# Pool-side construction of the partition index column and the bias high/low split, in the raw-Bass conditional-projection plus FP8-weight FFN kernel

A Trainium2 kernel in raw Bass, reviewed for correctness before it was run.

## The reference

~~~python
import numpy as np
import jax
import jax.numpy as jnp
def _softmax(x, axis=-1):
    return jax.nn.softmax(x, axis=axis)
def _gelu(x):
    return jax.nn.gelu(x, approximate=True)
def _silu(x):
    return jax.nn.silu(x)
def _sigmoid(x):
    return jax.nn.sigmoid(x)
def _layernorm(x, axis=-1, eps=1e-05):
    m = jnp.mean(x, axis=axis, keepdims=True)
    v = jnp.var(x, axis=axis, keepdims=True)
    return (x - m) / jnp.sqrt(v + eps)
def _scatter_add(tgt, idx, src, axis=0):
    return tgt.at[idx].add(src)
def _segment_sum(src, seg, n):
    return jax.ops.segment_sum(src, seg, n)
kernel_name = 'mk_adaln_ffn_d1_seqx_r8_cbd707'
def setup_inputs(seed: int=0):
    np.random.seed(seed)
    _w = jnp.asarray
    def _rec_inputs():
        import jax
        import jax.numpy as jnp
        _rk = jax.random.key(seed)
        x = -0.000125 + 0.9999 * jax.random.normal(jax.random.fold_in(_rk, 1), (32, 32, 256), jnp.float32)
        _lenS = 32 - jax.random.randint(jax.random.fold_in(_rk, 7), (32,), 0, max(1, 32 // 4) + 1, jnp.int32)
        _lenS2 = 32 - jax.random.randint(jax.random.fold_in(_rk, 8), (32,), 0, max(1, 32 // 4) + 1, jnp.int32)
        itok_B_0_7 = jax.random.randint(jax.random.fold_in(_rk, 11), (32,), 0, 8, jnp.int32)
        fside_8xS_0 = -0.00162727 + 0.0609077 * jax.random.normal(jax.random.fold_in(_rk, 12), (8, 32), jnp.float32)
        return (x, itok_B_0_7, fside_8xS_0)
    x, itok_B_0_7, fside_8xS_0 = _rec_inputs()
    def _L0_cond_setup():
        import jax, jax.numpy as jnp
        import numpy as np
        B, C, T = (64, 32, 256)
        D, N = (32, 8)
        key = jax.random.key(seed)
        k_x, k_s, k_w, k_b = jax.random.split(key, 4)
        scale = 1.0 / np.sqrt(C)
        x = jax.random.normal(k_x, (B, C, T), dtype=jnp.float32)
        subjects = jax.random.randint(k_s, (B,), 0, N, dtype=jnp.int64)
        weights = jax.random.normal(k_w, (N, C, D), dtype=jnp.float32) * scale
        bias = jax.random.normal(k_b, (N, D), dtype=jnp.float32) * scale
        return {'x': x, 'subjects': subjects, 'weights': weights, 'bias': bias}
    _L0_cond_all = _L0_cond_setup()
    _L0_cond_in = {k: v for k, v in _L0_cond_all.items() if k in ('weights',)}
    del _L0_cond_all
    def _L0_ffn_setup():
        import jax, jax.numpy as jnp
        import numpy as np
        B, S, H, I = (1, 64, 256, 768)
        def _quantized_matmul(x, w, scale):
            wq = w.astype(jnp.float8_e4m3fn).astype(x.dtype)
            y = jnp.einsum('bsi,io->bso', x, wq)
            return y * scale
        key = jax.random.key(seed)
        ks = jax.random.split(key, 7)
        return {'x': jax.random.normal(ks[0], (B, S, H), dtype=jnp.float32), 'gate_w': jax.random.normal(ks[1], (H, I), dtype=jnp.float32) * 0.02, 'up_w': jax.random.normal(ks[2], (H, I), dtype=jnp.float32) * 0.02, 'down_w': jax.random.normal(ks[3], (I, H), dtype=jnp.float32) * 0.02, 'gate_scale': jax.random.uniform(ks[4], (I,), dtype=jnp.float32, minval=0.5, maxval=1.5), 'up_scale': jax.random.uniform(ks[5], (I,), dtype=jnp.float32, minval=0.5, maxval=1.5), 'down_scale': jax.random.uniform(ks[6], (H,), dtype=jnp.float32, minval=0.5, maxval=1.5)}
    _L0_ffn_all = _L0_ffn_setup()
    _L0_ffn_in = {k: v for k, v in _L0_ffn_all.items() if k in ('gate_w', 'up_w', 'down_w', 'gate_scale', 'up_scale', 'down_scale')}
    del _L0_ffn_all
    return {'x': x, 'itok_B_0_7': itok_B_0_7, 'fside_8xS_0': fside_8xS_0, 'L0_cond_weights': _L0_cond_in['weights'], 'L0_ffn_gate_w': _L0_ffn_in['gate_w'], 'L0_ffn_up_w': _L0_ffn_in['up_w'], 'L0_ffn_down_w': _L0_ffn_in['down_w'], 'L0_ffn_gate_scale': _L0_ffn_in['gate_scale'], 'L0_ffn_up_scale': _L0_ffn_in['up_scale'], 'L0_ffn_down_scale': _L0_ffn_in['down_scale']}
def reference(x, itok_B_0_7, fside_8xS_0, L0_cond_weights, L0_ffn_gate_w, L0_ffn_up_w, L0_ffn_down_w, L0_ffn_gate_scale, L0_ffn_up_scale, L0_ffn_down_scale):
    import jax
    import jax.numpy as jnp
    def _L0_cond_ref(x, subjects, weights, bias):
        import jax, jax.numpy as jnp
        import numpy as np
        B, C, T = (64, 32, 256)
        D, N = (32, 8)
        w = weights[subjects]
        b = bias[subjects]
        out = jnp.einsum('bct,bcd->bdt', x, w)
        out = out + b[:, :, None]
        return out
    def _L0_ffn_ref(x, gate_w, up_w, down_w, gate_scale, up_scale, down_scale):
        import jax, jax.numpy as jnp
        import numpy as np
        B, S, H, I = (1, 64, 256, 768)
        def _quantized_matmul(x, w, scale):
            wq = w.astype(jnp.float8_e4m3fn).astype(x.dtype)
            y = jnp.einsum('bsi,io->bso', x, wq)
            return y * scale
        gate = jax.nn.silu(_quantized_matmul(x, gate_w, gate_scale))
        up = _quantized_matmul(x, up_w, up_scale)
        fuse = gate * up
        return _quantized_matmul(fuse, down_w, down_scale)
    x = x + _L0_ffn_ref(_L0_cond_ref(x, itok_B_0_7, L0_cond_weights, fside_8xS_0), L0_ffn_gate_w, L0_ffn_up_w, L0_ffn_down_w, L0_ffn_gate_scale, L0_ffn_up_scale, L0_ffn_down_scale)
    return x
_drawn_inputs = setup_inputs
def setup_inputs(seed=0):
    import zlib
    import numpy as np
    out = dict(_drawn_inputs(seed))
    spreads = {}
    factors = {'fside_8xS_0': 8.0,
     'L0_ffn_gate_scale': 5.005,
     'L0_ffn_up_scale': 5.915,
     'L0_ffn_down_scale': 5.704}
    for name, (base, spread) in spreads.items():
        noise = np.random.default_rng([zlib.crc32(name.encode()), seed]).standard_normal(out[name].shape)
        drawn = base * np.exp(spread * noise) if base else spread * noise
        out[name] = jnp.asarray(drawn.astype(out[name].dtype))
    for name, factor in factors.items():
        out[name] = (out[name] * factor).astype(out[name].dtype)
    return out
~~~

## The kernel before

This version failed with a data race:

~~~text
RaceCondition: Serialization hazard (Pool instruction with Q7 core 0 writing SBUF partitions 32-47 then Pool instruction with Q7 core 2 writing SBUF partitions 32-47): the earlier instruction is Pool instruction #7 and engine Pool is only synchronized with Pool instructions through #4 when the current instruction issues; two Q7 cores both reading, or both writing, the same 16 SBUF partitions at the same time can corrupt data and hang the Pool engine (seen on trn2 hardware). Make the Pool engine wait for the earlier instruction's completion before it issues the current one.
Earlier instruction:
I-187 :  PL Iota out=[dt.float32@iota_p_set+32:[[1, 32], [1, 1]]] pattern=[[0, 1]] base=0 channel_multiplier=1  update:S[iota_made]++1
Current instruction:
I-191 :  PL TensorCopy wait:S[const_ld]>=16 out=[dt.float32r@bias_r_set:[[32, 128], [1, 32]]] in=[dt.float32@const_in_set+256:[[300, 128], [1, 32]]]  update:S[bias_hi_made]++1
~~~

~~~python
from contextlib import ExitStack
import concourse.bass as bass
from concourse import mybir
ALU = mybir.AluOpType
ACT = mybir.ActivationFunctionType
BF16 = mybir.dt.bfloat16
F32 = mybir.dt.float32
F32R = mybir.dt.float32r
I32 = mybir.dt.int32
U32 = mybir.dt.uint32
P = 128
def adaln_ffn(
    nc: bass.Bass,
    x: bass.AP,
    subjects: bass.AP,
    consts: bass.AP,
    weights: bass.AP,
    down_scale: bass.AP,
    out: bass.AP,
):
    B, C, T = out.shape
    D = C
    N = 8
    J = P // C
    G = B // J
    KC = T // P
    IC = weights.shape[0]
    HALVES = 2
    TOK = B * D // HALVES
    GH = G // HALVES
    GU = 2 * KC * P
    WCOL = GU + T
    STEPS = IC * HALVES
    LAG = 2
    SLOTS = 4
    BITS = 3
    PAIRS = N // 2
    LAST = 2
    LO_ROW = 32
    WARM = (8, 2, 1, 1)
    STEP = [(i, n) for i in range(IC - 3) for n in range(HALVES)] + [(i, n) for n in range(HALVES)
                                                                     for i in range(IC - 3, IC)]
    HALF_DONE = [max(s for s, (_, m) in enumerate(STEP) if m == n) for n in range(HALVES)]
    assert TOK == 512 and B * C == G * P and weights.shape[2] == WCOL
    EXPONENT = 0x7F800000
    LEAST = 2.0 ** -6
    BELOW = 1.0 - 2.0 ** -15
    SHIFT = 2.0 ** (23 - 3)
    BIAS = N * D
    SCALES = BIAS + D
    CONSTS = SCALES + 2 * IC
    FLAT = G
    out_rows = out.rearrange("(g j) c t -> (j c) g t", j=J)
    with ExitStack() as ctx:
        def sb(name, shape, dt=F32):
            return ctx.enter_context(nc.sbuf_tensor(name, shape, dt))
        def ps(name, shape):
            return ctx.enter_context(nc.psum_tensor(name, shape, F32))
        def sem(name):
            return ctx.enter_context(nc.semaphore(name))
        x_sb = sb("x_sb", [P, G, T])
        subj_i = sb("subj_i", [P, G + B], I32)
        const_in = sb("const_in", [P, CONSTS])
        cond_rep = const_in[:, 0:BIAS].rearrange("p (q e d) -> p q e d", e=2, d=D)
        bias_in = const_in[:, BIAS:BIAS + D]
        scale_col = const_in[:, SCALES:CONSTS]
        down_sc = sb("down_sc", [P, T])
        w_in = sb("w_in", [P, IC, WCOL])
        w_big = sb("w_big", [P, IC, WCOL])
        w_q = sb("w_q", [P, IC, WCOL], F32R)
        bit_of = sb("bit_of", [P, BITS], I32)
        iota_p = sb("iota_p", [P, 1])
        big_least = sb("big_least", [P, 1])
        warm = sb("warm", [P, P], BF16)
        ones_f = sb("ones_f", [P, P])
        ones_r = sb("ones_r", [P, P], F32R)
        pick_b = sb("pick_b", [P, B])
        cond_bd = sb("cond_bd", [P, G, P])
        bits_sb = sb("bits_sb", [P, BITS - 1, G], I32)
        bias_r = sb("bias_r", [P, D], F32R)
        bias_tok = sb("bias_tok", [P, B, D], F32R)
        h_hi = sb("h_hi", [P, HALVES, KC, TOK], F32R)
        h_lo = sb("h_lo", [P, HALVES, KC, TOK], F32R)
        silu = sb("silu", [P, 2, TOK])
        f_hi = sb("f_hi", [P, SLOTS, TOK], F32R)
        f_lo = sb("f_lo", [P, SLOTS, TOK], F32R)
        y_sc = sb("y_sc", [P, G, T])
        res = sb("res", [P, G, T])
        acc = ps("acc", [P, 4, 512])
        gu = ps("gu", [P, 2, 2, 512])
        warm_ps = gu[:, 0, 0]
        tree = [gu[:, 0, 1].rearrange("p (q g d) -> p q g d", g=GH, d=D),
                gu[:, 1, 0].rearrange("p (q g d) -> p q g d", g=GH, d=D)]
        bits = [gu[:, 1, 1, 0:G].bitcast(I32), bits_sb[:, 0], bits_sb[:, 1]]
        subj_in = sem("subj_in")
        const_ld = sem("const_ld")
        down_sc_ld = sem("down_sc_ld")
        x_ld = [sem(f"x_ld{n}") for n in range(HALVES)]
        w_ld = [sem(f"w_ld{i}") for i in range(IC)]
        warm_set = sem("warm_set")
        iota_made = sem("iota_made")
        ones_set = sem("ones_set")
        least_set = sem("least_set")
        bit_set = sem("bit_set")
        bd_zeroed = sem("bd_zeroed")
        bits_made = sem("bits_made")
        bias_pick_made = sem("bias_pick_made")
        tree_even = [sem(f"tree_even{n}") for n in range(HALVES)]
        tree_level = [sem(f"tree_level{n}") for n in range(HALVES)]
        cond_placed = [sem(f"cond_placed{n}") for n in range(HALVES)]
        bias_hi_made = sem("bias_hi_made")
        bias_lo_made = sem("bias_lo_made")
        bias_placed = sem("bias_placed")
        ones_made = sem("ones_made")
        h_made = sem("h_made")
        h_hi_made = sem("h_hi_made")
        h_lo_made = sem("h_lo_made")
        quant_power = sem("quant_power")
        quant_big = sem("quant_big")
        sum_dve = sem("sum_dve")
        sum_pool = sem("sum_pool")
        quant_dve = sem("quant_dve")
        quant_pool = sem("quant_pool")
        gate_made = sem("gate_made")
        up_made = sem("up_made")
        silu_made = sem("silu_made")
        fuse_made = sem("fuse_made")
        f_hi_made = sem("f_hi_made")
        f_lo_made = sem("f_lo_made")
        down_made = sem("down_made")
        y_made = sem("y_made")
        y_scaled = sem("y_scaled")
        res_dve = sem("res_dve")
        res_pool = sem("res_pool")
        stored = sem("stored")
        block = ctx.enter_context(nc.Block())
        GATE = KC * P
        BIGS = ((0, 0, GU), (1, 0, WCOL), (0, GU, WCOL)) + tuple((i, 0, WCOL) for i in range(2, IC))
        DVE_PIECES = ((0, 0, GATE), (0, GU, WCOL), (2, 0, WCOL), (1, GU, WCOL))
        POOL_PIECES = ((0, GATE, GU), (1, 0, GU)) + tuple((i, 0, WCOL) for i in range(3, IC))
        def big_count(i, lo):
            return 1 + [b for b, (t, l, h) in enumerate(BIGS) if t == i and l <= lo < h][0]
        def wait_quant(eng, i, lo):
            for pieces, done in ((DVE_PIECES, quant_dve), (POOL_PIECES, quant_pool)):
                for e, (t, l, h) in enumerate(pieces):
                    if t == i and l <= lo < h:
                        eng.wait_ge(done, e + 1)
        @block.sync
        def _(sp):
            def load_x(n):
                sp.dma_start(x_sb[:, n * GH:(n + 1) * GH], x[n]).then_inc(x_ld[n], 16)
            def load_w(i):
                sp.dma_start(w_in[:, i], weights[i]).then_inc(w_ld[i], 16)
            sp.dma_start(const_in[:], consts).then_inc(const_ld, 16)
            load_x(0)
            load_w(1)
            load_x(1)
            for i in range(2, IC):
                load_w(i)
            sp.dma_start(down_sc[:], down_scale.partition_broadcast(P)).then_inc(down_sc_ld, 16)
            for m0, m1, pool_tiles, dve_tiles in ((0, 2, 1, 1), (2, 4, 2, 2), (4, 5, 3, 2), (5, 7, 4, 3), (7, 8, 4, 4)):
                sp.wait_ge(res_pool, pool_tiles)
                sp.wait_ge(res_dve, dve_tiles)
                sp.dma_start(out_rows[:, m0:m1], res[:, m0:m1]).then_inc(stored, 16)
            sp.wait_ge(stored, 16 * 5)
        @block.scalar
        def _(act):
            act.dma_start(subj_i[:], subjects).then_inc(subj_in, 16)
            act.dma_start(w_in[:, 0], weights[0]).then_inc(w_ld[0], 16)
            def big(b):
                i, lo, hi = BIGS[b]
                act.wait_ge(quant_power, 1 + max(i, 0 if b == 0 else 1))
                nc.scalar.activation(w_big[:, i, lo:hi], w_big[:, i, lo:hi], ACT.Relu, bias=big_least[:],
                                     scale=BELOW * SHIFT).then_inc(quant_big, 1)
            nc.scalar.preload_act_table(ACT.Silu)
            act.wait_ge(const_ld, 16)
            nc.scalar.copy(tree[0][:, 2:PAIRS], cond_rep[:, 2:PAIRS, 0].unsqueeze(2).to_broadcast([P, 2, GH, D])
                           ).then_inc(tree_even[0], 1)
            nc.scalar.copy(tree[1], cond_rep[:, :, 0].unsqueeze(2).to_broadcast([P, PAIRS, GH, D])
                           ).then_inc(tree_even[1], 1)
            def place(n):
                groups = slice(n * GH, (n + 1) * GH)
                act.wait_ge(tree_level[n], BITS)
                for j in range(0, 2):
                    rows = slice(j * C, (j + 1) * C)
                    nc.scalar.copy(cond_bd[rows, groups, j * D:(j + 1) * D],
                                   tree[n][rows, 0]).then_inc(cond_placed[n], 1)
            def high_of_h(n, k):
                act.wait_ge(h_made, KC * n + k + 1)
                nc.scalar.copy(h_hi[:, n, k], acc[:, KC * n + k]).then_inc(h_hi_made, 1)
            act.wait_ge(bd_zeroed, 1)
            act.wait_ge(least_set, 1)
            place(0)
            big(0)
            high_of_h(0, 0)
            big(1)
            place(1)
            high_of_h(0, 1)
            big(2)
            high_of_h(1, 0)
            high_of_h(1, 1)
            def silu_of(s):
                act.wait_ge(gate_made, s + 1)
                if s >= 2:
                    act.wait_ge(fuse_made, s - 1)
                i = STEP[s][0]
                nc.scalar.activation(silu[:, s % 2], gu[:, s % 2, 0], ACT.Silu,
                                     scale=scale_col[:, i:i + 1]).then_inc(silu_made, 1)
            def round_of(s, cols, count):
                act.wait_ge(fuse_made, count)
                if s >= SLOTS:
                    act.wait_ge(down_made, s - SLOTS + 1)
                nc.scalar.copy(f_hi[:, s % SLOTS, cols], gu[:, s % 2, 1, cols]).then_inc(f_hi_made, 1)
            for s in range(STEPS):
                silu_of(s)
                if s < IC - 2:
                    big(s + 3)
                if s < STEPS - 1:
                    round_of(s, slice(0, TOK), s + 1)
            for q in range(LAST):
                round_of(STEPS - 1, slice(q * TOK // LAST, (q + 1) * TOK // LAST), STEPS + q)
        @block.gpsimd
        def _(pool):
            for r in range(0, P, LO_ROW):
                nc.gpsimd.iota(iota_p[r:r + LO_ROW], [[0, 1]], base=0, channel_multiplier=1,
                               allow_small_or_imprecise_dtypes=True).then_inc(iota_made, 1)
            pool.wait_ge(const_ld, 16)
            nc.gpsimd.tensor_copy(bias_r[:], bias_in).then_inc(bias_hi_made, 1)
            pool.wait_ge(bias_hi_made, 1)
            nc.gpsimd.tensor_tensor(bias_r[LO_ROW:2 * LO_ROW], bias_in[LO_ROW:2 * LO_ROW],
                                    bias_r[LO_ROW:2 * LO_ROW].bitcast(F32), ALU.subtract).then_inc(bias_lo_made, 1)
            pool.wait_ge(bias_pick_made, 1)
            pool.wait_ge(bias_lo_made, 1)
            for n in range(HALVES):
                batches = slice(n * TOK // D, (n + 1) * TOK // D)
                shape = [P, TOK // D, D]
                nc.gpsimd.tensor_tensor(bias_tok[:, batches], pick_b[:, batches].unsqueeze(2).to_broadcast(shape),
                                        bias_r[:].bitcast(F32).unsqueeze(1).to_broadcast(shape),
                                        ALU.mult).then_inc(bias_placed, 1)
            for e, (i, lo, hi) in enumerate(POOL_PIECES):
                pool.wait_ge(quant_big, big_count(i, lo))
                nc.gpsimd.tensor_tensor(w_in[:, i, lo:hi], w_in[:, i, lo:hi], w_big[:, i, lo:hi],
                                        ALU.add).then_inc(sum_pool, 1)
                pool.wait_ge(sum_pool, e + 1)
                nc.gpsimd.tensor_tensor(w_q[:, i, lo:hi], w_in[:, i, lo:hi], w_big[:, i, lo:hi],
                                        ALU.subtract).then_inc(quant_pool, 1)
            for m, scaled in ((1, 1), (2, 2), (4, 3), (5, 4)):
                pool.wait_ge(x_ld[m // GH], 16)
                pool.wait_ge(y_scaled, scaled)
                nc.gpsimd.tensor_tensor(res[:, m], y_sc[:, m], x_sb[:, m], ALU.add).then_inc(res_pool, 1)
        @block.vector
        def _(dve):
            def power(i, lo=0, hi=WCOL):
                dve.wait_ge(w_ld[i], 16)
                nc.vector.tensor_scalar(w_big[:, i, lo:hi].bitcast(U32), w_in[:, i, lo:hi].bitcast(U32), EXPONENT,
                                        0, ALU.bitwise_and, ALU.bitwise_or).then_inc(quant_power, 1)
            def add_big(e):
                i, lo, hi = DVE_PIECES[e]
                dve.wait_ge(quant_big, big_count(i, lo))
                nc.vector.tensor_tensor(w_in[:, i, lo:hi], w_in[:, i, lo:hi], w_big[:, i, lo:hi],
                                        ALU.add).then_inc(sum_dve, 1)
            def take_big(e):
                i, lo, hi = DVE_PIECES[e]
                dve.wait_ge(sum_dve, e + 1)
                nc.vector.tensor_tensor(w_q[:, i, lo:hi], w_in[:, i, lo:hi], w_big[:, i, lo:hi],
                                        ALU.subtract).then_inc(quant_dve, 1)
            nc.vector.memset(warm[:].bitcast(U32), 0).then_inc(warm_set, 1)
            nc.vector.memset(ones_f[:], 1.0).then_inc(ones_set, 1)
            nc.vector.memset(big_least[:], LEAST * SHIFT).then_inc(least_set, 1)
            for k in range(BITS):
                nc.vector.memset(bit_of[:, k:k + 1], 1 << k).then_inc(bit_set, 1)
            nc.vector.memset(cond_bd[:], 0.0).then_inc(bd_zeroed, 1)
            dve.wait_ge(ones_set, 1)
            nc.vector.tensor_copy(ones_r[:], ones_f[:]).then_inc(ones_made, 1)
            dve.wait_ge(subj_in, 16)
            dve.wait_ge(bit_set, BITS)
            nc.vector.tensor_tensor(bits[0], subj_i[:, 0:G], bit_of[:, 0:1].to_broadcast([P, G]),
                                    ALU.bitwise_and).then_inc(bits_made, 1)
            nc.vector.tensor_tensor(bits_sb[:], subj_i[:, 0:G].unsqueeze(1).to_broadcast([P, BITS - 1, G]),
                                    bit_of[:, 1:BITS].unsqueeze(2).to_broadcast([P, BITS - 1, G]),
                                    ALU.bitwise_and).then_inc(bits_made, 1)
            dve.wait_ge(iota_made, P // LO_ROW)
            nc.vector.tensor_tensor(pick_b[:], subj_i[:, FLAT:FLAT + B], iota_p[:].to_broadcast([P, B]),
                                    ALU.is_equal).then_inc(bias_pick_made, 1)
            def select(n):
                groups = slice(n * GH, (n + 1) * GH)
                for k in range(BITS):
                    left = PAIRS >> k
                    if k == 0:
                        dve.wait_ge(tree_even[n], 2 - n)
                        to = tree[n]
                        data = cond_rep[:, :, 1].unsqueeze(2).to_broadcast([P, PAIRS, GH, D])
                    else:
                        dve.wait_ge(tree_level[n], k)
                        step = 1 << (k - 1)
                        to = tree[n][:, 0:PAIRS:2 * step]
                        data = tree[n][:, step:PAIRS:2 * step]
                    mask = bits[k][:, groups].unsqueeze(1).unsqueeze(3).to_broadcast([P, left, GH, D])
                    nc.vector.copy_predicated(to, mask, data).then_inc(tree_level[n], 1)
            def place(n):
                groups = slice(n * GH, (n + 1) * GH)
                dve.wait_ge(tree_level[n], BITS)
                for j in range(2, J):
                    rows = slice(j * C, (j + 1) * C)
                    nc.vector.tensor_copy(cond_bd[rows, groups, j * D:(j + 1) * D],
                                          tree[n][rows, 0]).then_inc(cond_placed[n], 1)
            dve.wait_ge(const_ld, 16)
            nc.vector.tensor_copy(tree[0][:, 0:2], cond_rep[:, 0:2, 0].unsqueeze(2).to_broadcast([P, 2, GH, D])
                                  ).then_inc(tree_even[0], 1)
            dve.wait_ge(bits_made, 2)
            select(0)
            dve.wait_ge(bd_zeroed, 1)
            place(0)
            power(0)
            power(1)
            select(1)
            place(1)
            add_big(0)
            take_big(0)
            def rest_of_h(n):
                for k in range(KC):
                    dve.wait_ge(h_hi_made, KC * n + k + 1)
                    nc.vector.tensor_tensor(h_lo[:, n, k], acc[:, KC * n + k], h_hi[:, n, k].bitcast(F32),
                                            ALU.subtract).then_inc(h_lo_made, 1)
            rest_of_h(0)
            rest_of_h(1)
            power(2)
            def fuse_of(s, cols):
                dve.wait_ge(up_made, s + 1)
                dve.wait_ge(silu_made, s + 1)
                i = STEP[s][0]
                nc.vector.scalar_tensor_tensor(
                    gu[:, s % 2, 1, cols], gu[:, s % 2, 1, cols], scale_col[:, IC + i:IC + i + 1],
                    silu[:, s % 2, cols], ALU.mult, ALU.mult).then_inc(fuse_made, 1)
            def rest_of(s, cols, count):
                dve.wait_ge(f_hi_made, count)
                if s >= SLOTS:
                    dve.wait_ge(down_made, s - SLOTS + 1)
                nc.vector.tensor_tensor(f_lo[:, s % SLOTS, cols], gu[:, s % 2, 1, cols],
                                        f_hi[:, s % SLOTS, cols].bitcast(F32),
                                        ALU.subtract).then_inc(f_lo_made, 1)
            whole = slice(0, TOK)
            def scale_y(m0, m1):
                col = (m0 % 2) * T
                nc.vector.tensor_tensor(y_sc[:, m0:m1],
                                        acc[:, m0 // 2, col:col + (m1 - m0) * T].rearrange("p (m t) -> p m t", t=T),
                                        down_sc[:].unsqueeze(1).to_broadcast([P, m1 - m0, T]),
                                        ALU.mult).then_inc(y_scaled, 1)
            def add_x(m, count):
                dve.wait_ge(y_scaled, count)
                nc.vector.tensor_tensor(res[:, m], y_sc[:, m], x_sb[:, m], ALU.add).then_inc(res_dve, 1)
            for s in range(STEPS - 1):
                fuse_of(s, whole)
                if s == 0:
                    add_big(1)
                    take_big(1)
                elif s == 2:
                    take_big(2)
                elif s == 3:
                    add_big(3)
                    take_big(3)
                rest_of(s, whole, s + 1)
                if s == 0:
                    power(3)
                elif s == 1:
                    add_big(2)
                elif s == 3:
                    power(4)
                elif s == 4:
                    power(5)
            dve.wait_ge(down_sc_ld, 16)
            for n in range(HALVES):
                dve.wait_ge(x_ld[n], 16)
            dve.wait_ge(down_made, HALF_DONE[0] + 1)
            scale_y(0, 2)
            scale_y(2, 4)
            add_x(0, 1)
            pieces = [slice(q * TOK // LAST, (q + 1) * TOK // LAST) for q in range(LAST)]
            for q in range(LAST):
                fuse_of(STEPS - 1, pieces[q])
            for q in range(LAST):
                rest_of(STEPS - 1, pieces[q], STEPS + q)
            add_x(3, 2)
            dve.wait_ge(y_made, 2)
            scale_y(4, 5)
            scale_y(5, 6)
            dve.wait_ge(y_made, 4)
            scale_y(6, 8)
            add_x(6, 5)
            add_x(7, 5)
        @block.tensor
        def _(pe):
            def keep_warm(count):
                for _ in range(count):
                    nc.tensor.matmul(warm_ps, warm[:], warm[:].unsqueeze(1).to_broadcast([P, TOK // P, P]), start=True, stop=True)
            pe.wait_ge(warm_set, 1)
            keep_warm(WARM[0])
            for k in range(BITS):
                pe.wait_ge(tree_level[0], k + 1)
                keep_warm(WARM[k + 1])
            for n in range(HALVES):
                pe.wait_ge(cond_placed[n], J)
                pe.wait_ge(x_ld[n], 16)
                for k in range(KC):
                    bank = acc[:, KC * n + k]
                    for g in range(GH):
                        nc.tensor.matmul(bank[:, g * P:(g + 1) * P], x_sb[:, n * GH + g, k * P:(k + 1) * P],
                                         cond_bd[:, n * GH + g], start=(g == 0), stop=False,
                                         skip_group_check=True)
                    if k == 0:
                        pe.wait_ge(ones_made, 1)
                        pe.wait_ge(bias_placed, n + 1)
                    nc.tensor.matmul(bank, ones_r[:], bias_tok[:, n * TOK // D:(n + 1) * TOK // D],
                                     start=False, stop=True, skip_group_check=True).then_inc(h_made, 1)
            GU_ORDER = (((0, 0), (1, 0), (0, 1), (1, 1)), ((0, 0), (0, 1), (1, 0), (1, 1)))
            def gate_up(s):
                i, n = STEP[s]
                if s >= 2:
                    pe.wait_ge(silu_made, s - 1)
                wait_quant(pe, i, 0)
                for v, part in GU_ORDER[s < 2]:
                    h, h_sem = ((h_hi, h_hi_made), (h_lo, h_lo_made))[v]
                    if part == 1 and v == 0 and i == 0:
                        wait_quant(pe, i, GATE)
                    if part == 1 and v == 0 and s >= 2:
                        pe.wait_ge(f_lo_made, s - 1)
                    for k in range(KC):
                        if s < 2:
                            pe.wait_ge(h_sem, KC * n + k + 1)
                        col = (part * KC + k) * P
                        last = nc.tensor.matmul(gu[:, s % 2, part], w_q[:, i, col:col + P], h[:, n, k],
                                                start=(v == 0 and k == 0), stop=(v == 1 and k == KC - 1))
                    if v == 1:
                        last.then_inc((gate_made, up_made)[part], 1)
            def down_tile(s, v, m):
                i, n = STEP[s]
                tile = n * GH + m
                return nc.tensor.matmul(acc[:, tile // 2, (tile % 2) * T:(tile % 2 + 1) * T],
                                        (f_hi, f_lo)[v][:, s % SLOTS, m * P:(m + 1) * P], w_q[:, i, GU:WCOL],
                                        start=(i == 0 and v == 0 and tile % 2 == 0),
                                        stop=(i == IC - 1 and v == 1), skip_group_check=True)
            def down(s):
                i, n = STEP[s]
                wait_quant(pe, i, GU)
                pe.wait_ge(f_hi_made, s + 1)
                for m in range(GH):
                    down_tile(s, 0, m)
                pe.wait_ge(f_lo_made, s + 1)
                for m in range(GH):
                    last = down_tile(s, 1, m)
                last.then_inc(down_made, 1)
            for s in range(STEPS):
                gate_up(s)
                if s >= LAG:
                    down(s - LAG)
            down(STEPS - 2)
            for q in range(LAST):
                pe.wait_ge(f_hi_made, STEPS + q)
                for m in range(q * GH // LAST, (q + 1) * GH // LAST):
                    down_tile(STEPS - 1, 0, m)
                pe.wait_ge(f_lo_made, STEPS + q)
                for m in range(q * GH // LAST, (q + 1) * GH // LAST):
                    down_tile(STEPS - 1, 1, m).then_inc(y_made, 1)
def _layouts(inputs):
    import numpy as np
    x = np.asarray(inputs["x"])
    subjects = np.asarray(inputs["itok_B_0_7"]).reshape(-1)
    bias = np.asarray(inputs["fside_8xS_0"])
    cond = np.asarray(inputs["L0_cond_weights"])
    gate, up, down = (np.asarray(inputs[f"L0_ffn_{n}_w"]) for n in ("gate", "up", "down"))
    scales = [np.asarray(inputs[f"L0_ffn_{n}_scale"]) for n in ("gate", "up")]
    b, c, t = x.shape
    n, _, d = cond.shape
    j = P // c
    g = b // j
    kc, ic = t // P, gate.shape[1] // P
    halves = x.reshape(2, g // 2, j, c, t).transpose(0, 2, 3, 1, 4).reshape(2, P, g // 2, t)
    own = np.repeat(subjects.reshape(g, j).T, c, axis=0)
    subj = np.concatenate([own, np.tile(subjects[None], (P, 1))], axis=1)
    cond_rows = np.tile(cond.transpose(1, 0, 2).reshape(c, n * d), (j, 1))
    bias_rows = np.zeros((P, d), bias.dtype)
    bias_rows[0:n] = bias
    bias_rows[32:32 + n] = bias
    scale_cols = np.concatenate([s.reshape(ic, P).T for s in scales], axis=1)
    consts = np.concatenate([cond_rows, bias_rows, scale_cols], axis=1)
    parts = [w.reshape(kc, P, ic, P).transpose(2, 1, 0, 3).reshape(ic, P, kc * P) for w in (gate, up)]
    weights = np.concatenate([*parts, down.reshape(ic, P, t)], axis=2)
    return {"x": halves, "subjects": subj, "consts": consts, "weights": weights,
            "down_scale": np.asarray(inputs["L0_ffn_down_scale"])}
def kernel(**inputs):
    import numpy as _np
    import concourse.bacc as _bacc
    from concourse import mybir as _mybir
    from concourse.bass_utils import run_bass_kernel_spmd as _run
    nc = _bacc.Bacc("TRN2", target_bir_lowering=False, num_devices=1)
    arrays, args = {}, []
    for name, a in _layouts(inputs).items():
        a = _np.ascontiguousarray(a)
        arrays[f"in_{name}_dram"] = a
        args.append(nc.dram_tensor(f"in_{name}_dram", a.shape, _mybir.dt.from_np(a.dtype), kind="ExternalInput").ap())
    shape = _np.asarray(inputs["x"]).shape
    args.append(nc.dram_tensor("out_0_dram", shape, _mybir.dt.float32, kind="ExternalOutput").ap())
    adaln_ffn(nc, *args)
    r = _run(nc, [arrays], core_ids=[0])
    return r.results[0]["out_0_dram"]
~~~

## The change

The change removes the hazard between a Pool instruction that starts at partition 32 and a full-height Pool instruction that follows it. The index column is now written by one 128-partition iota, and a second iota then rewrites partitions 32 to 63 with 0 to 31. Each is followed by a wait on `iota_made`, so no two Q7 cores touch the same 16 partitions at once. VectorE's wait before it builds `pick_b` drops from four increments to two to match.

~~~diff
--- before.py
+++ after.py
@@ -220,11 +220,14 @@
             for q in range(LAST):
                 round_of(STEPS - 1, slice(q * TOK // LAST, (q + 1) * TOK // LAST), STEPS + q)
         @block.gpsimd
         def _(pool):
-            for r in range(0, P, LO_ROW):
-                nc.gpsimd.iota(iota_p[r:r + LO_ROW], [[0, 1]], base=0, channel_multiplier=1,
-                               allow_small_or_imprecise_dtypes=True).then_inc(iota_made, 1)
+            nc.gpsimd.iota(iota_p[:], [[0, 1]], base=0, channel_multiplier=1,
+                           allow_small_or_imprecise_dtypes=True).then_inc(iota_made, 1)
+            pool.wait_ge(iota_made, 1)
+            nc.gpsimd.iota(iota_p[LO_ROW:2 * LO_ROW], [[0, 1]], base=0, channel_multiplier=1,
+                           allow_small_or_imprecise_dtypes=True).then_inc(iota_made, 1)
+            pool.wait_ge(iota_made, 2)
             pool.wait_ge(const_ld, 16)
             nc.gpsimd.tensor_copy(bias_r[:], bias_in).then_inc(bias_hi_made, 1)
             pool.wait_ge(bias_hi_made, 1)
             nc.gpsimd.tensor_tensor(bias_r[LO_ROW:2 * LO_ROW], bias_in[LO_ROW:2 * LO_ROW],
@@ -278,9 +281,9 @@
                                     ALU.bitwise_and).then_inc(bits_made, 1)
             nc.vector.tensor_tensor(bits_sb[:], subj_i[:, 0:G].unsqueeze(1).to_broadcast([P, BITS - 1, G]),
                                     bit_of[:, 1:BITS].unsqueeze(2).to_broadcast([P, BITS - 1, G]),
                                     ALU.bitwise_and).then_inc(bits_made, 1)
-            dve.wait_ge(iota_made, P // LO_ROW)
+            dve.wait_ge(iota_made, 2)
             nc.vector.tensor_tensor(pick_b[:], subj_i[:, FLAT:FLAT + B], iota_p[:].to_broadcast([P, B]),
                                     ALU.is_equal).then_inc(bias_pick_made, 1)
             def select(n):
                 groups = slice(n * GH, (n + 1) * GH)
~~~

## The check

The check is the build for the chip, then a run in the instruction-level simulator with its race detector on. The run must end, and the outputs must be finite and agree with the reference within bounds. The ways it can end:

A. it passes
B. a data race: two accesses to the same memory (SBUF, PSUM or DRAM) that nothing orders, a PSUM bank conflict among them
C. a semaphore race: a wait that different increments can meet, or an increment or clear that is not ordered with a wait and can change what the wait sees
D. deadlock or hang: instructions wait on each other for ever, whether the build finds the cycle, the simulator stops, or the run times out
E. NaN or inf turns up in an output or on the way
F. wrong values: finite, but they differ from the reference by more than the check allows
G. a read of memory that was never written or still holds another tile's data, or an access out of bounds
H. the build refuses the kernel: no space, an operand or instruction that the hardware rules do not allow, or a check of the builder such as low-precision accumulation
I. the chip stops the program with an error

## The review, before the run

**Changed Pool code.** The full iota maps core k to partitions 16k to 16k+15. The second iota starts at partition 32, so core 0 writes 32-47, which core 2 wrote before. `pool.wait_ge(iota_made, 1)` orders the two, and `pool.wait_ge(iota_made, 2)` orders the second iota before the full-height `tensor_copy` into `bias_r`. The partial subtract on 32:64 is fenced by `bias_hi_made` in front and `bias_lo_made` behind. Later Pool instructions are full height. The reported hazard is closed.

**Values.** Partitions 0-31 hold 0-31, 32-63 hold 0-31, and 64-127 hold 64-127. Subjects are 0-7, so `pick_b` is zero on rows 64-127, where `bias_rows` is zero too. Rows 0-7 carry the high part of the bias and rows 32-39 the rest. Safe.

**Counts on `iota_made`.** There are two increments, and VectorE waits for 2. Pool's wait for 1 precedes the second increment. No ambiguity.

**PSUM reuse.** `tree[0]`, `tree[1]` and `bits[0]` share banks with `gu`. TensorE reaches `gate_up` only after `cond_placed[n]` reaches 4, so those readers have finished. `acc` is reused by `down` only after `h_lo_made` has reached 4. The start flags clear each bank once, and later column ranges overwrite. Safe.

**ScalarE beside VectorE in one bank.** ScalarE fills `tree[0][:, 2:PAIRS]` while VectorE fills `tree[0][:, 0:2]`. Both wait only on `const_ld`. The columns are disjoint, but the bank and quadrants are the same. The last step's halves (`round_of` on one half, `fuse_of` on the other) do the same. The Trainium skill's PSUM page counts this as a collision on the chip. If the detector checks that pair of engines, the `tree[0]` case would be reported early.

**Order of the quantisation stages.** This is the least trusted place. `quant_power` is raised only by VectorE's `power(i)`, once per call. ScalarE's `big(b)` waits for `1 + max(i, 0 if b == 0 else 1)`. With IC = 6, `BIGS` indices 3, 4, 5, 6 are tiles 2, 3, 4, 5. In ScalarE's loop, `if s < IC - 2: big(s + 3)` runs between `silu_of(s)` and `round_of(s, ...)`.

- s = 0: `big(3)`, tile 2, needs 3. `power(2)` ran before VectorE's loop. Met.
- s = 1: `big(4)`, tile 3, needs 4. `power(3)` follows VectorE's `rest_of(0)`. Met.
- s = 2: `big(5)`, tile 4, needs 5. The fifth increment is `power(4)`, issued under `elif s == 3`, after `rest_of(3)`.

VectorE cannot reach that point. At s = 2 it runs `fuse_of(2)` and `take_big(2)`, then `rest_of(2)` waits for `f_hi_made` to reach 3. The third increment is ScalarE's `round_of(2)`, which stands behind `big(5)` in ScalarE's in-order stream.

So ScalarE waits for `quant_power` 5 while it stands at 4, and VectorE waits for `f_hi_made` 3 while it stands at 2. Neither can move. TensorE then stops in `down(2)` or on `f_lo_made`, Pool waits for `quant_big` 6 for tile 4, and SyncE never stores. No other instruction raises either semaphore. The change does not touch this code, and the earlier version stopped at the start of Pool's program, before this point ran.

**Rest of the schedule.** `add_big(1)` needs `quant_big` 3, `add_big(2)` needs 4, and `add_big(3)` needs 2. All are reachable. The tail counts on `y_scaled`, `res_pool` and `res_dve` match the five stores. `stored` totals 80.

**Numerics.** The magic constant gives a step of 2^-9 for exponents up to 2^-6 and p/8 above, as e4m3 does. Nothing doubtful at these weights.

The cycle is certain on the code as written. The only real competitor is an earlier report of the shared `tree[0]` bank.

Chances: A 2%, B 19%, C 2%, D 72%, E 1%, F 2%, G 1%, H 1%, I 0%.

Forecast: D.

## The result

The version failed with a data race.

~~~text
PsumBankConflict: PSUM bank conflict (core 0): DVE WRITE(gu) and the earlier Activation WRITE(gu) both use PSUM bank 5, partitions 0-31, and nothing orders them: the earlier instruction is Activation instruction #3 and engine DVE is only synchronized with Activation instructions through #0. Two engines may not access one 2048-byte PSUM bank within the same 32-partition quadrant at the same time, reads included and whether or not their bytes overlap (here partitions 0-127 on Activation and 0-127 on DVE): the bank is one single-ported RAM per partition and the hardware does not arbitrate. On trn2 the NEFF runs to completion and NRT reports TRAINIUM_NC_ERROR_TYPE_PSUM_COLLISION (NRT_EXEC_COMPLETED_WITH_ERR, code 1004), a colliding read can return corrupted data and a colliding Activation or DVE write is mostly dropped; measured for every pairing of a PE write, an Activation read or write and a DVE read or write in one block, clean across quadrants and across banks. Order the two with a semaphore wait, or put them on different banks. (neuron-cc's scheduler fences such pairs, in a pass concourse does not run; Tile serializes the accesses to each PSUM bank.)
Prior Instruction I-83 : ACT TensorCopy wait:S[const_ld]>=16 out=[dt.float32@gu_set+768:[[2048, 128], [1, 256]]] in=[dt.float32@const_in_set+128:[[300, 128], [64, 2], [0, 4], [1, 32]]]  update:S[tree_even0]++1
Current Instruction I-248 : DVE TensorCopy wait:S[const_ld]>=16 out=[dt.float32@gu_set+512:[[2048, 128], [1, 256]]] in=[dt.float32@const_in_set:[[300, 128], [64, 2], [0, 4], [1, 32]]]  update:S[tree_even0]++1
~~~

## The repair

A later version passed the same check. Against the failing version:

~~~diff
--- before.py
+++ after.py
@@ -82,16 +82,17 @@
         h_hi = sb("h_hi", [P, HALVES, KC, TOK], F32R)
         h_lo = sb("h_lo", [P, HALVES, KC, TOK], F32R)
         silu = sb("silu", [P, 2, TOK])
+        fuse_last = sb("fuse_last", [P, TOK])
         f_hi = sb("f_hi", [P, SLOTS, TOK], F32R)
         f_lo = sb("f_lo", [P, SLOTS, TOK], F32R)
         y_sc = sb("y_sc", [P, G, T])
         res = sb("res", [P, G, T])
         acc = ps("acc", [P, 4, 512])
         gu = ps("gu", [P, 2, 2, 512])
+        gu_flat = gu.rearrange("p s w c -> p (s w c)")
         warm_ps = gu[:, 0, 0]
-        tree = [gu[:, 0, 1].rearrange("p (q g d) -> p q g d", g=GH, d=D),
-                gu[:, 1, 0].rearrange("p (q g d) -> p q g d", g=GH, d=D)]
-        bits = [gu[:, 1, 1, 0:G].bitcast(I32), bits_sb[:, 0], bits_sb[:, 1]]
+        tree = [gu_flat[:, at:at + 512].rearrange("p (q g d) -> p q g d", g=GH, d=D) for at in (512 + 256, 3 * 512)]
+        bits = [acc[:, 3, 0:G].bitcast(I32), bits_sb[:, 0], bits_sb[:, 1]]
         subj_in = sem("subj_in")
         const_ld = sem("const_ld")
         down_sc_ld = sem("down_sc_ld")
@@ -145,6 +146,8 @@
                 for e, (t, l, h) in enumerate(pieces):
                     if t == i and l <= lo < h:
                         eng.wait_ge(done, e + 1)
+        def fused(s):
+            return fuse_last if s == STEPS - 1 else gu[:, s % 2, 1]
         @block.sync
         def _(sp):
             def load_x(n):
@@ -210,11 +213,13 @@
                 act.wait_ge(fuse_made, count)
                 if s >= SLOTS:
                     act.wait_ge(down_made, s - SLOTS + 1)
-                nc.scalar.copy(f_hi[:, s % SLOTS, cols], gu[:, s % 2, 1, cols]).then_inc(f_hi_made, 1)
+                nc.scalar.copy(f_hi[:, s % SLOTS, cols], fused(s)[:, cols]).then_inc(f_hi_made, 1)
             for s in range(STEPS):
                 silu_of(s)
-                if s < IC - 2:
+                if s < 2:
                     big(s + 3)
+                elif s in (3, 4):
+                    big(s + 2)
                 if s < STEPS - 1:
                     round_of(s, slice(0, TOK), s + 1)
             for q in range(LAST):
@@ -333,13 +338,13 @@
                 dve.wait_ge(silu_made, s + 1)
                 i = STEP[s][0]
                 nc.vector.scalar_tensor_tensor(
-                    gu[:, s % 2, 1, cols], gu[:, s % 2, 1, cols], scale_col[:, IC + i:IC + i + 1],
+                    fused(s)[:, cols], gu[:, s % 2, 1, cols], scale_col[:, IC + i:IC + i + 1],
                     silu[:, s % 2, cols], ALU.mult, ALU.mult).then_inc(fuse_made, 1)
             def rest_of(s, cols, count):
                 dve.wait_ge(f_hi_made, count)
                 if s >= SLOTS:
                     dve.wait_ge(down_made, s - SLOTS + 1)
-                nc.vector.tensor_tensor(f_lo[:, s % SLOTS, cols], gu[:, s % 2, 1, cols],
+                nc.vector.tensor_tensor(f_lo[:, s % SLOTS, cols], fused(s)[:, cols],
                                         f_hi[:, s % SLOTS, cols].bitcast(F32),
                                         ALU.subtract).then_inc(f_lo_made, 1)
             whole = slice(0, TOK)
@@ -367,9 +372,8 @@
                     power(3)
                 elif s == 1:
                     add_big(2)
-                elif s == 3:
+                elif s == 2:
                     power(4)
-                elif s == 4:
                     power(5)
             dve.wait_ge(down_sc_ld, 16)
             for n in range(HALVES):
~~~

## Which parts matter

Each of these was run through the same check:

- only the part of the repair at lines 85 to 85 (from `f_hi = sb("f_hi", [P, SLOTS, TOK], F32R)`) of the failing version: failed with a data race, as before
- only the part of the repair at lines 91 to 94 (from `warm_ps = gu[:, 0, 0]`) of the failing version: deadlocked ("DeadlockException: Deadlock detected! / simulate(): machine quiescent with 20 timeline(s) still parked — deadlock: /   core 0 I-123: parked on SemWait { wait: SyncWait { sync_type: semaphore, id: 132, ant_name: Some("quant_power"), wait_mode: sem_ge_imm, wait_value: Some(5), wait_reg: None }, receive_overhead_ns: 8 }")
- the repair without its part at lines 91 to 94 (from `warm_ps = gu[:, 0, 0]`) of the failing version: failed with a data race, as before
- the repair without its part at lines 213 to 218 (from `nc.scalar.copy(f_hi[:, s % SLOTS, cols], gu[:, s % 2, 1, cols]).then_i`) of the failing version: deadlocked ("DeadlockException: Deadlock detected! / simulate(): machine quiescent with 22 timeline(s) still parked — deadlock: /   core 0 I-123: parked on SemWait { wait: SyncWait { sync_type: semaphore, id: 132, ant_name: Some("quant_power"), wait_mode: sem_ge_imm, wait_value: Some(5), wait_reg: None }, receive_overhead_ns: 8 }")
- the repair without its part at lines 336 to 336 (from `gu[:, s % 2, 1, cols], gu[:, s % 2, 1, cols], scale_col[:, IC + i:IC +`) of the failing version: read memory that it had not written, or went out of bounds ("RuntimeError: Attempt to read data for sbuf tensor fuse_last (id: 27) accessed memory that's uninitialized")
- the repair without its part at lines 342 to 372 (from `nc.vector.tensor_tensor(f_lo[:, s % SLOTS, cols], gu[:, s % 2, 1, cols`) of the failing version: deadlocked ("DeadlockException: Deadlock detected! / simulate(): machine quiescent with 21 timeline(s) still parked — deadlock: /   core 0 I-128: parked on SemWait { wait: SyncWait { sync_type: semaphore, id: 132, ant_name: Some("quant_power"), wait_mode: sem_ge_imm, wait_value: Some(5), wait_reg: None }, receive_overhead_ns: 8 }")

## Why

**The fault.** `gu` is declared as `ps("gu", [P, 2, 2, 512])`, so each 512-column fp32 slice is one 2 KiB PSUM bank. `acc` takes four banks before it. `tree[0]` was `gu[:, 0, 1]`, which is the whole of bank 5, columns 512 to 1023 of `gu`. Two engines fill it:

- ScalarE: `nc.scalar.copy(tree[0][:, 2:PAIRS], ...)`. With `PAIRS` = 4, `GH` = 4 and `D` = 32, this is 256 columns from 512 + 2·128 = 768, the tool's `gu_set+768`.
- VectorE: `nc.vector.tensor_copy(tree[0][:, 0:2], ...)`, 256 columns from 512, the tool's `gu_set+512`.

The columns are disjoint, but the bank and the 128 partitions are the same. The wait attached to each copy is `const_ld` reaching 16, which one DMA meets for both; VectorE's earlier waits do not cover ScalarE's copy. The semaphore that records both copies, `tree_even[0]`, is waited on only later, in `select(0)`: `dve.wait_ge(tree_even[n], 2 - n)`. That comes after VectorE's own write and so cannot order it.

The message says VectorE is synchronised with Activation only through #0, while the ScalarE copy is #3. Counting ScalarE's program (subjects DMA, weight DMA, this copy) gives 3. That numbering is inferred.

**What the change did.** The edited iota lines play no part. The pair stands in unchanged lines, and the previous version's report came from Pool. Nothing is reported against the new iota order in any later run.

**The part that removes it.** The hunk at lines 91 to 94 does. `tree[0]` now starts at 512 + 256 = 768 and spans 768 to 1279. Its first two entries lie in bank 5 and its last two in bank 6, so the two copies use different banks. `tree[1]` moves to 1536, all of bank 7, and `bits[0]` leaves bank 7 for `acc[:, 3]`. Otherwise VectorE's read of `bits[0]` in `select(0)` could meet ScalarE's fill of `tree[1]`; that variant is not run. With this hunk alone the race report is gone; the repair without it races as before. It is a cure: the accesses no longer share a bank. An added `dve.wait_ge(tree_even[0], 1)` before VectorE's copy should also order them (not run).

**The second fault.** With only that hunk, the run deadlocks on `quant_power` with wait value 5. Only `big(5)`, tile 4, asks for 5. In ScalarE's trip s = 2 the order is `silu_of(2)`, `big(5)`, `round_of(2)`. In VectorE's trip s = 2 `rest_of(2)` stands before the next trip's `power(4)`, under `elif s == 3`. `big(5)` waits for `power(4)`'s increment; `rest_of(2)` waits for `round_of(2)`. The repair issues `power(4)` and `power(5)` at s = 2 and moves `big(5)` and `big(6)` to s = 3 and 4. Leaving out either the ScalarE or the VectorE hunk deadlocks on the same value.

**The rest.** `fuse_last` moves the last step's product to SBUF. Before, ScalarE's `round_of` of one half read the bank into which VectorE's second `fuse_of` wrote, with no order between them. No run isolates that pair, so whether the detector would report it is not settled. The declaration alone changes nothing, and omitting the line that writes it gives an uninitialised read.

## On a chip

It can do harm on a chip if the two copies overlap in time, which the common `const_ld` release makes possible. The Trainium skill's PSUM page measures ScalarE and VectorE writes to one bank and quadrant as a collision even at disjoint columns: most of a colliding write is dropped and the run ends with status 1004. The tool's message says the same.

## The review in hindsight

The review named the cause and chose another letter. It wrote that ScalarE fills `tree[0][:, 2:PAIRS]` while VectorE fills `tree[0][:, 0:2]`, that "Both wait only on `const_ld`", and that the bank and quadrants are the same. It then made the outcome depend on "If the detector checks that pair of engines", and gave B 19% against 72% for D.

That condition was the step left open. The PSUM rule it cited covers ScalarE with VectorE, writes included, and option B names PSUM bank conflicts. What remained was which fault comes first. VectorE's program has the `tree[0]` copy before `select(0)`, `power(0)` and the whole step loop, while the cycle needs trip s = 2 of that loop. Both copies execute before the cycle can close, and the race was reported first.

The deadlock itself was traced correctly. The run with only the bank move parks on `quant_power` with wait value 5, as the review counted. One detail was loose: TensorE would stop in `gate_up(4)`, on `f_lo_made` 3, before it reaches `down(2)`.

## What to carry to other kernels

When two engines fill parts of one PSUM tensor, work out the bank and 32-partition quadrant of each write. Disjoint columns within one bank do not help, and a shared DMA wait releases both engines without ordering them. When a fix removes a reported race, look for unchanged faults behind it; here a bank conflict and then a deadlock followed. If several faults are present, rank them by how early their instructions execute before naming the first failure.
